# A change to a kernel

A Trainium2 kernel in raw Bass. Each change is traced through the code before it is run; then its result is given, and at the end why.

## The inputs

From the reference program:

~~~python
kernel_name = 'mk_audio_tower_d2_tok_audfeat1024_r4_10583d'
~~~

The reference program's inputs, by name, type and shape:

~~~text
x: float32 [64, 64, 256]
L0_tok_W1: float32 [1024, 256]
L0_tok_b1: float32 [256]
L0_tok_W2: float32 [256, 256]
L0_tok_b2: float32 [256]
L0_attn_w_q: float32 [256, 256]
L0_attn_w_k: float32 [256, 256]
L0_attn_w_v: float32 [256, 256]
L0_attn_w_o: float32 [256, 256]
L0_ffn_w_gate: float32 [256, 8]
L0_ffn_w_expert: float32 [256, 256]
L0_ffn_b_expert: float32 [256]
L1_attn_phazor_real: float32 [256]
L1_attn_phazor_imag: float32 [256]
L1_attn_phazor_init_real: float32 [256]
L1_attn_phazor_init_imag: float32 [256]
L1_attn_last_conv_real: float32 [256]
L1_attn_last_conv_imag: float32 [256]
L1_ffn_Wg: float32 [256, 8]
L1_ffn_W1: float32 [8, 256, 512]
L1_ffn_W2: float32 [8, 256, 512]
L1_ffn_W3: float32 [8, 512, 256]
~~~

## The kernel

This version passes the check below. Parts that the changes do not touch are left out, as marked.

~~~python
from contextlib import ExitStack
import concourse.bass as bass
from concourse import mybir
F32 = mybir.dt.float32
BF16 = mybir.dt.bfloat16
I32 = mybir.dt.int32
ALU = mybir.AluOpType
ACT = mybir.ActivationFunctionType
AX = mybir.AxisListType.X
def audio_tower_kernel(
    nc, x, W1, b1, W2, b2, w_q, w_k, w_v, w_o, w_gate, w_expert, b_expert,
    ph_re, ph_im, pi_re, pi_im, lc_re, lc_im, Wg, M1, M2, M3, out,
):
    P = 128
    B, V, T_IN = x.shape
    DM = W1.shape[1]
    CH = DM // P
    STRIDE = 8
    L = T_IN // STRIDE
    NTOK = B * L
    TILES = NTOK // P
    TS = 4
    STEPS = TILES // TS
    SB = B // STEPS
    SN = TS * P
    BT = P // L
    NH = 16
    HD = DM // NH
    DBLK = DM // 32
    VW = HD + 1
    E = w_gate.shape[1]
    DE = DM + E
    CAPACITY = 100
    HID = M1.shape[2]
    HC = HID // P
    EPS = 1e-5
    MAGIC = 12582912.0
    SLOTS = (2 * NTOK + E * (P - 1)) // P
    PEEL = 3
    assert L == 32 and BT == TS and HD == 16 and SLOTS % 2 == 1
    xs = nc.dram_tensor("mixture_rows_in", [NTOK, DM], F32, kind="Internal").ap()
    ys = nc.dram_tensor("mixture_rows_out", [2 * NTOK + SLOTS * P, DM], F32, kind="Internal").ap()
# ... lines 43 to 45 left out
    with ExitStack() as ctx:
        def sb(name, shape, dt=F32):
            return ctx.enter_context(nc.sbuf_tensor(name, shape, dt))
        def sem(name):
            return ctx.enter_context(nc.semaphore(name))
        def part(t, lo, n):
            a = t[:]
            if len(a.shape) > 2:
                a = a.rearrange(" ".join(["p"] + [f"d{i}" for i in range(len(a.shape) - 1)]) + " -> p ("
                                + " ".join(f"d{i}" for i in range(len(a.shape) - 1)) + ")")
            return a[:, lo:lo + n]
# ... lines 57 to 73 left out
        b2r = sb("b2r", [P, DM])
        WT = sb("WT", [P, CH, 4, DM], BF16)
        WE = sb("WE", [P, CH, DE])
        bE = sb("bE", [P, DE])
        Wgs = sb("Wgs", [P, CH, E])
        M1s = sb("M1s", [P, E, CH, HID])
        M2s = sb("M2s", [P, E, CH, HID])
        M3s = sb("M3s", [P, E, HC, DM])
        wm = sb("wm", [P, 4])
        wmi = sb("wmi", [P, 4])
        wsum = sb("wsum", [P, 4])
        H = sb("H", [P, TILES, DM])
        EO = sb("EO", [P, TILES, DE])
# ... lines 87 to 94 left out
        QT = sb("QT", [P, TS, DBLK, 32])
        KT = sb("KT", [P, TS, DBLK, 64])
        Eb = sb("Eb", [P, 2, NH, 32])
        PT = sb("PT", [P, 2, NH, 32])
        O = sb("O", [P, TS, DM])
# ... lines 100 to 105 left out
        wraw = part(KT, 0, 4 * CH * DM).rearrange("p (w n) -> p w n", w=4)
        wter = PT[:].rearrange("p a h k -> p (a h k)").bitcast(BF16).rearrange("p (w c n) -> p w c n", w=4, c=CH)
        RT = part(qtok, 0, CH * SN)
# ... lines 109 to 124 left out
        def stats(n):
            return {k: sb(f"{k}_{n}", s) for k, s in dict(
                st=[P, TS, 6], mv=[P, TS, 2], ve=[P, TS], rstd=[P, TS], bs=[P, 2, TS], bv=[P, 2, TS], bve=[P, TS],
                rsb=[P, TS], am=[P, TS], sa=[P, TS], s=[P, TS], sw=[P, 4, TS]).items()}
        SB1, SD, SE = stats("in"), stats("att"), stats("ssm")
        SR = SB1
# ... lines 131 to 133 left out
        sv = sb("sv", [P, 20, CH])
        CT = sb("CT", [P, CH, L + 1])
        ST = sb("ST", [P, CH, L + 1])
# ... lines 137 to 150 left out
        psum = ctx.enter_context(nc.psum_tensor("psum", [P, 8, 512], F32))
        bank = [psum[:, i, :] for i in range(8)]
        def banks(i):
            return psum[:, i:i + 2, :].rearrange("p a b -> p (a b)")
        d_w1, d_x0, d_x1, d_w2, d_b, d_att, d_we = (
            sem(n) for n in "d_w1 d_x0 d_x1 d_w2 d_b d_att d_we".split())
# ... lines 157 to 159 left out
            sem(n) for n in "d_slot0 d_slot1 d_ys0 d_ys1".split())
        g_const, g_pow, g_ui, g_uc = (
            sem(n) for n in "g_const g_pow g_ui g_uc".split())
        v_chain, v_h, v_ask, v_y, v_xq, v_ob, v_oq = (
            sem(n) for n in "v_chain v_h v_ask v_y v_xq v_ob v_oq".split())
        v_hd, v_x2, v_sc, v_qk, v_sub, v_pt, v_o = (
            sem(n) for n in "v_hd v_x2 v_sc v_qk v_sub v_pt v_o".split())
        v_wabs, v_wt, a_xc, v_ur, v_yc, a_x4n, v_mask = (
            sem(n) for n in "v_wabs v_wt a_xc v_ur v_yc a_x4n v_mask".split())
        v_mask2, v_exp_no, v_exp, v_act, v_xx, v_eo = (
            sem(n) for n in "v_mask2 v_exp_no v_exp v_act v_xx v_eo".split())
        v_hfin, v_ra = (
            sem(n) for n in "v_hfin v_ra".split())
        p_wsum, p_wt, p_l1, p_l2, p_bv, p_xt, p_qkv = (
            sem(n) for n in "p_wsum p_wt p_l1 p_l2 p_bv p_xt p_qkv".split())
        p_s, p_pv, p_ob, p_ot, p_o, p_x2, p_e = (
            sem(n) for n in "p_s p_pv p_ob p_ot p_o p_x2 p_e".split())
# ... lines 177 to 182 left out
        a_x2, a_x3, a_x4, a_lg, a_gate, a_r, a_xr = (
            sem(n) for n in "a_x2 a_x3 a_x4 a_lg a_gate a_r a_xr".split())
        a_sil, a_at, a_y = (
            sem(n) for n in "a_sil a_at a_y".split())
        v_nm, v_uim = (sem(n) for n in "v_nm v_uim".split())
        d_back = [sem(f"d_back{t}") for t in range(STEPS)]
        v_hot, v_row, v_src, g_tile, a_part, p_tab = (
            sem(n) for n in "v_hot v_row v_src g_tile a_part p_tab".split())
        block = ctx.enter_context(nc.Block())
        def wait(eng, s, n):
            if n > 0:
                eng.wait_ge(s, n)
        def done(slot, lag):
            return max(0, min(STEPS, slot - lag + 1))
        def step_of(slot, lag):
            i = slot - lag
            return i if 0 <= i < STEPS else None
        A_LAG, B_LAG, C_LAG, D_LAG = 0, 1, 2, 3
        SLOTS_OF_STEPS = STEPS + D_LAG
        N_LAG, S_LAG, R_LAG, L_LAG = 0, 1, 2, 3
        @block.sync
        def _(sp):
            w1_v = W1.rearrange("(v s r) d -> s v r d", s=2, r=STRIDE)
            xv = x.rearrange("b v t -> v b t")
            def load_x(i):
                s_x = (d_x0, d_x1)[i % 2]
                sp.dma_start(xin[0:64, i % 2], xv[:, SB * i:SB * (i + 1), :]).then_inc(s_x, 16)
                sp.dma_start(xin[64:128, i % 2, :, 0:T_IN - STRIDE],
                             xv[:, SB * i:SB * (i + 1), STRIDE:T_IN]).then_inc(s_x, 16)
# ... lines 212 to 220 left out
            sp.dma_start(WE[:, :, DM:], w_gate.rearrange("(c p) d -> p c d", p=P)).then_inc(d_we, 16)
            sp.dma_start(Wgs[:], Wg.rearrange("(c p) d -> p c d", p=P)).then_inc(d_we, 16)
            for i in range(2, STEPS):
                sp.wait_ge(p_l1, CH * (i - 1))
                load_x(i)
            sp.wait_ge(g_const, 22)
            for i in range(STEPS):
                sp.wait_ge(a_qkv, TS * (i + 1))
                if i > 0:
                    sp.wait_ge(p_pv, BT * i)
# ... lines 231 to 255 left out
        def _(pool):
# ... lines 257 to 259 left out
            for t, v in ((ident_b, 0.0), (ident, 0.0), (tri_b, 1.0), (batch_mean, 1.0 / L), (ones_e, 1.0),
                         (ones, 1.0), (ones_b, 1.0), (mhalf, -0.5), (reset_t, 1.0)):
                gp.memset(t[:], v).then_inc(g_const, 1)
            gp.memset(bE[:, DM:], 0.0).then_inc(g_const, 1)
            gp.iota(rank_w[:], pattern=[[-1, E]], base=E, channel_multiplier=0,
                    allow_small_or_imprecise_dtypes=True).then_inc(g_const, 1)
            gp.iota(slot_no[:], pattern=[[1, SLOTS]], base=0, channel_multiplier=0,
                    allow_small_or_imprecise_dtypes=True).then_inc(g_const, 1)
            pool.wait_ge(g_const, 13)
            for t in (ident_b, ident):
                gp.affine_select(out=t[:], in_=t[:], compare_op=ALU.not_equal, fill=1.0, base=0,
                                 pattern=[[-1, P]], channel_multiplier=1).then_inc(g_const, 1)
            gp.affine_select(out=tri_b[:], in_=tri_b[:], compare_op=ALU.is_ge, fill=0.0, base=0,
                             pattern=[[1, P]], channel_multiplier=-1).then_inc(g_const, 1)
            bm = batch_mean[:].rearrange("p (a b) -> p a b", b=L)
            gp.affine_select(out=bm, in_=bm, compare_op=ALU.is_ge, fill=0.0, base=0,
                             pattern=[[-L, BT], [0, L]], channel_multiplier=1).then_inc(g_const, 1)
            pool.wait_ge(g_const, 17)
            gp.affine_select(out=bm, in_=bm, compare_op=ALU.is_ge, fill=0.0, base=L - 1,
                             pattern=[[L, BT], [0, L]], channel_multiplier=-1).then_inc(g_const, 1)
            gp.memset(reset_t[:, :, 0:1], 0.0).then_inc(g_const, 1)
            gp.memset(ktok[:], 0.0).then_inc(g_const, 1)
            gp.memset(vtok[:], 1.0).then_inc(g_const, 1)
# ... lines 283 to 290 left out
            def power(dst, src):
                asked[0] += 1
                pool.wait_ge(v_ask, asked[0])
                gp.tensor_tensor(dst, src, mhalf[:, 0:src.shape[-1]], ALU.pow).then_inc(g_pow, 1)
            power(sv[:, 3, :], sv[:, 2, :])
            for slot in range(SLOTS_OF_STEPS):
                if step_of(slot, D_LAG) is not None:
                    power(SD["rsb"][:], SD["bve"][:])
                if step_of(slot, B_LAG) is not None:
                    power(SB1["rstd"][:], SB1["ve"][:])
                    power(SB1["rsb"][:], SB1["bve"][:])
                if step_of(slot, D_LAG) is not None:
                    power(SD["rstd"][:], SD["ve"][:])
            def cbl(u):
                return u.rearrange("p (c b l) -> p c b l", c=CH, l=L)
            def table(a):
                return a.rearrange("p c (a l) -> p c a l", a=1).to_broadcast([P, CH, SB, L])
# ... lines 308 to 332 left out
            def fetch(j):
                wait(pool, p_xr, j - 1)
                gp.indirect_dma_start(xrow[:, j % 2, :], None, xs,
                                      bass.IndirectOffsetOnAxis(ap=src_i[:, j:j + 1], axis=0)
                                      ).then_inc((d_slot0, d_slot1)[j % 2], 16)
            def deliver(j):
                pool.wait_ge(a_y, j + 1)
                gp.indirect_dma_start(ys, bass.IndirectOffsetOnAxis(ap=dst_i[:, j:j + 1], axis=0),
                                      yrow[:, j % 2, :], None).then_inc((d_ys0, d_ys1)[j % 2], 16)
# ... lines 342 to 348 left out
        def _(act):
            a = nc.scalar
            def pad(i):
                act.wait_ge((d_x0, d_x1)[i % 2], 32 * (i // 2 + 1))
                a.activation(xin[64:128, i % 2, :, T_IN - STRIDE:T_IN],
                             xin[64:128, i % 2, :, T_IN - STRIDE - 1:T_IN - STRIDE].to_broadcast([64, SB, STRIDE]),
                             ACT.Copy).then_inc(a_pad, 1)
            for n, v in enumerate((ph_re, ph_im, pi_re, pi_im, lc_re, lc_im)):
                act.dma_start(vec[:, n, :], v.rearrange("(c p) -> p c", p=P),
                              allow_slow_non_contiguous=True).then_inc(d_vec, 16)
            act.dma_start(b1c[:], b1.rearrange("(c p) -> p c", p=P), allow_slow_non_contiguous=True).then_inc(d_b, 16)
            act.dma_start(b2r[:], b2.partition_broadcast(P)).then_inc(d_b, 16)
            act.dma_start(bE[:, 0:DM], b_expert.partition_broadcast(P)).then_inc(d_b, 16)
            pad(0)
            act.wait_ge(v_exp, 1)
            a.activation(sv[:, 4, :], sv[:, 5, :], ACT.Exp, scale=-1.0).then_inc(a_r, 1)
            for c in range(CH):
                act.wait_ge(p_wt, c + 1)
# ... lines 367 to 369 left out
            def exps(i, batches):
                for b in batches:
                    act.wait_ge(v_sub, BT * i + b + 1)
                    a.activation(Eb[:, b % 2], Eb[:, b % 2], ACT.Exp).then_inc(a_exp, 1)
            for slot in range(SLOTS_OF_STEPS):
# ... lines 375 to 379 left out
                        a.activation(h1T[:, c, :], bank[c], ACT.Relu, bias=b1c[:, c:c + 1]).then_inc(a_h1, 1)
                    if iA + 1 < STEPS:
                        pad(iA + 1)
                if iD is not None:
                    act.wait_ge(p_ot, iD + 1)
                    wait(act, p_o, TS * iD)
                    a.activation(oqT[:].rearrange("p c n -> p (c n)"), bank[3].bitcast(BF16), ACT.Copy).then_inc(a_ot, 1)
                if iB is not None:
                    act.wait_ge(p_xt, iB + 1)
# ... lines 389 to 392 left out
                if iB is not None:
                    act.wait_ge(v_sc, iB + 1)
                    wait(act, v_qk, iB)
                    wait(act, d_vp, 16 * BT * TS * iB)
                    if iB == 0:
                        act.wait_ge(g_const, 21)
                    for t in range(TS):
                        act.wait_ge(p_qkv, TS * iB + t + 1)
                        qk = bank[(3, 5)[t % 2]]
# ... lines 402 to 409 left out
                if iD is not None:
                    act.wait_ge(p_x2, iD + 1)
                    wait(act, v_xq, done(slot, B_LAG))
                    a.activation(xT.rearrange("p c n -> p (c n)"), banks(0), ACT.Copy).then_inc(a_x2, 1)
                if iC is not None:
                    exps(iC, range(2, BT))
            act.wait_ge(v_xx, 1)
            a.activation(ra[:, 5], ra[:, 3], ACT.Exp).then_inc(a_gate, 1)
            norms = [0]
            def norm(S, i, rows, signal):
                norms[0] += 1
                act.wait_ge(v_nm, norms[0])
                for t in range(TS):
                    r = a.activation(rows(t), H[:, TS * i + t, :], ACT.Identity, bias=S["am"][:, t:t + 1],
                                     scale=S["rstd"][:, t:t + 1])
                r.then_inc(signal, 1)
# ... lines 426 to 444 left out
            def slot_rows(j, u):
                act.wait_ge(p_xr, j + 1)
                a.activation(xrT[:, u].rearrange("p c n -> p (c n)"), bank[u][:, 0:DM], ACT.Copy).then_inc(a_xr, 1)
            def slot_silu(j, u):
                act.wait_ge(p_up_h, j + 1)
                a.activation(sil[:, u, :], bank[2], ACT.Silu).then_inc(a_sil, 1)
            def slot_act(j, u):
                act.wait_ge(p_at, j + 1)
                a.activation(actT[:, u].rearrange("p c n -> p (c n)"), bank[4 + u], ACT.Copy).then_inc(a_at, 1)
            def slot_out(j, u, stored):
                act.wait_ge(p_dn, j + 1)
                if stored is not None:
                    act.wait_ge((d_ys0, d_ys1)[u], stored)
                a.activation(yrow[:, u, :], bank[6 + u][:, 0:DM], ACT.Copy).then_inc(a_y, 1)
            def slot_step(j, u, stored):
                slot_act(j, u)
                if not isinstance(j, int) or j + 2 < SLOTS:
                    slot_rows(j + 2, u)
                if not isinstance(j, int) or j + 1 < SLOTS:
                    slot_silu(j + 1, 1 - u)
                slot_out(j, u, stored)
# ... lines 466 to 476 left out
        def _(dve):
            v = nc.vector
            chain = [0]
            def ln(ins):
                chain[0] += 1
                ins.then_inc(v_chain, 1)
            def own():
                dve.wait_ge(v_chain, chain[0])
            asked = [0]
            def ask(ins):
                asked[0] += 1
                ins.then_inc(v_ask, 1)
            def answered(later=0):
                dve.wait_ge(g_pow, asked[0] - later)
# ... lines 491 to 518 left out
            ln(v.tensor_tensor(t[15], t[13], t[13], ALU.mult))
            own()
            ask(v.tensor_tensor(t[2], t[14], t[15], ALU.add))
            answered()
            ln(v.memset(CT[:, :, 0:1], 1.0))
            ln(v.memset(ST[:, :, 0:1], 0.0))
            one = lambda a_: a_.rearrange("p (c a) -> p c a", a=1)
# ... lines 526 to 560 left out
            own()
            dve.wait_ge(a_r, 1)
            ln(v.tensor_tensor(t[18], t[14], t[4], ALU.mult))
            ln(v.scalar_tensor_tensor(t[19], t[16], -1.0, t[4], ALU.mult, ALU.mult))
            dve.wait_ge(p_wsum, 1)
            ln(v.tensor_scalar(wm[:], bank[6][:, 0:4], 1.0 / (DM * DM), 1e-5, ALU.mult, ALU.max))
            own()
            ln(v.reciprocal(wmi[:], wm[:]))
            own()
            for w in range(4):
                ln(v.tensor_scalar(wraw[:, w, :], wraw[:, w, :], wmi[:, w:w + 1], MAGIC, ALU.mult, ALU.add))
            own()
            allw = wraw.rearrange("p w n -> p (w n)")
            ln(v.tensor_scalar(allw, allw, MAGIC, 1.0, ALU.subtract, ALU.min))
            own()
            v.tensor_scalar(wter.rearrange("p w c n -> p (w c n)"), allw, -1.0, None, ALU.max).then_inc(v_wt, 1)
            def norm_stats(S, rows):
                for t_ in range(TS):
                    ln(v.bn_stats(S["st"][:, t_, :], rows(t_)))
                own()
                for t_ in range(TS):
                    ln(v.bn_aggr(S["mv"][:, t_, :], S["st"][:, t_, :]))
                own()
            def ask_rstd(S):
                ask(v.tensor_scalar(S["ve"][:], S["mv"][:, :, 1], EPS, None, ALU.add))
            def minus_mean(S):
                v.scalar_tensor_tensor(S["am"][:], S["mv"][:, :, 0], -1.0, S["rstd"][:], ALU.mult, ALU.mult
                                       ).then_inc(v_nm, 1)
            def scales(S, rows, weights):
                ln(v.tensor_reduce(S["am"][:], rows, AX, ALU.max, apply_absolute_value=True))
                answered()
                own()
                ln(v.tensor_tensor(S["am"][:], S["am"][:], S["rsb"][:], ALU.mult))
                own()
                ln(v.tensor_scalar(S["sa"][:], S["am"][:], 1e-5, 1.0 / 127.0, ALU.max, ALU.mult))
                own()
                ln(v.reciprocal(S["s"][:], S["sa"][:]))
                for n_, (w_, extra) in enumerate(weights):
                    ln(v.tensor_scalar(S["sw"][:, n_, :], S["sa"][:], wm[:, w_:w_ + 1], extra, ALU.mult, ALU.mult))
                own()
                ln(v.tensor_tensor(S["s"][:], S["s"][:], S["rsb"][:], ALU.mult))
                own()
            def minus_max(i, b):
                m = mx[:, b % 2, :]
                s_ = bank[b % 2].rearrange("p (h k) -> p h k", k=32)
                dve.wait_ge(p_s, BT * i + b + 1)
                ln(v.tensor_reduce(m, s_, AX, ALU.max))
                own()
                wait(dve, v_pt, BT * i + b - 1)
                v.tensor_tensor(Eb[:, b % 2], s_, m.rearrange("p (h a) -> p h a", a=1).to_broadcast([P, NH, 32]),
                                ALU.subtract).then_inc(v_sub, 1)
            def turn(i, b):
                dve.wait_ge(a_exp, BT * i + b + 1)
                wait(dve, p_pv, BT * i + b - 1)
                v.transpose(PT[:, b % 2].rearrange("p h k -> p (h k)"), Eb[:, b % 2].rearrange("p h k -> p (h k)")
                            ).then_inc(v_pt, 1)
            for slot in range(SLOTS_OF_STEPS):
                iA, iB, iC, iD = (step_of(slot, lag) for lag in (A_LAG, B_LAG, C_LAG, D_LAG))
                if iD is not None:
                    norm_stats(SD, lambda t_: O[:, t_, :])
                    mean, var = SD["mv"][:, :, 0], SD["mv"][:, :, 1]
                    ln(v.tensor_copy(SD["bs"][:, 0, :], mean))
                    ln(v.tensor_tensor(SD["st"][:, :, 0], mean, mean, ALU.mult))
                    own()
                    v.tensor_tensor(SD["bs"][:, 1, :], SD["st"][:, :, 0], var, ALU.add).then_inc(v_ob, 1)
                if iB is not None:
                    i = iB
                    dve.wait_ge(v_h, TS * (i + 1))
                    wait(dve, p_e, TS * done(slot - 1, D_LAG))
                    norm_stats(SB1, lambda t_: H[:, TS * i + t_, :])
                if iD is not None:
                    dve.wait_ge(p_ob, iD + 1)
                    ln(v.tensor_copy(SD["bv"][:].rearrange("p a t -> p (a t)"), bank[3][:, 0:2 * TS]))
                    own()
# ... lines 635 to 639 left out
                    ask(v.tensor_scalar(SD["bve"][:], e2, 0.0, EPS, ALU.max, ALU.add))
                    for t_ in range(TS):
                        ln(v.tensor_scalar(O[:, t_, :], O[:, t_, :], mu[:, t_:t_ + 1], None, ALU.subtract))
                    own()
                    scales(SD, O[:], [(3, 1.0)])
                    for t_ in range(TS):
                        ln(v.tensor_scalar(O[:, t_, :], O[:, t_, :], SD["s"][:, t_:t_ + 1], MAGIC, ALU.mult, ALU.add))
                    own()
                    wait(dve, p_ot, iD)
                    v.tensor_scalar(oq[:], O[:], MAGIC, 127.0, ALU.subtract, ALU.min).then_inc(v_oq, 1)
                if iB is not None:
                    ask_rstd(SB1)
                    answered()
                    mean, var, r_ = SB1["mv"][:, :, 0], SB1["mv"][:, :, 1], SB1["rstd"]
                    ln(v.tensor_tensor(SB1["bs"][:, 1, :], var, r_[:], ALU.mult))
                    own()
                    v.tensor_tensor(SB1["bs"][:, 0, :], SB1["bs"][:, 1, :], r_[:], ALU.mult).then_inc(v_y, 1)
                    for t_ in range(TS):
                        ln(v.tensor_scalar(x1[:, t_, :], H[:, TS * iB + t_, :], mean[:, t_:t_ + 1], r_[:, t_:t_ + 1],
                                           ALU.subtract, ALU.mult))
# ... lines 660 to 670 left out
                if iC is not None:
                    minus_max(iC, 0)
                    minus_max(iC, 1)
                if iA is not None:
                    dve.wait_ge(d_b, 48)
                    for t_ in range(TS):
                        dve.wait_ge(p_l2, TS * iA + 2 * (t_ // 2) + 2)
                        v.tensor_tensor(H[:, TS * iA + t_, :], bank[6 + t_ // 2][:, DM * (t_ % 2):DM * (t_ % 2 + 1)],
                                        b2r[:], ALU.add).then_inc(v_h, 1)
                if iC is not None:
                    turn(iC, 0)
                    turn(iC, 1)
# ... lines 683 to 698 left out
                        r = v.tensor_scalar(O[:, t_, :], H[:, TS * iD + t_, :], SD["mv"][:, t_, 0:1],
                                            SD["rstd"][:, t_:t_ + 1], ALU.subtract, ALU.mult)
# ... lines 701 to 704 left out
                if iB is not None:
# ... lines 706 to 709 left out
                    v.transpose(QT[:].rearrange("p t n k -> p (t n k)"), qtok[:].rearrange("p t d -> p (t d)"))
                    v.transpose(KT[:].rearrange("p t n k -> p (t n k)"),
                                ktok[:].rearrange("p t n a b d -> p (t n a b d)")).then_inc(v_qk, 1)
                if iD is not None:
                    for t_ in range(TS):
                        dve.wait_ge(p_e, TS * iD + t_ + 1)
                        v.tensor_tensor(EO[:, TS * iD + t_, :], bank[6 + t_ % 2][:, 0:DE], bE[:], ALU.add
                                        ).then_inc(v_eo, 1)
                if iC is not None:
                    dve.wait_ge(p_pv, BT * (iC + 1))
                    wait(dve, p_x2, done(slot, D_LAG))
                    HB = NH // 4
                    rows = [bank[2 + k][:, 0:HB * TS * VW].rearrange("p (h t n) -> p h t n", h=HB, t=TS)
# ... lines 723 to 734 left out
            def best(logits, m, tie, oh, s1_, s2_):
                ln(v.tensor_reduce(m, logits, AX, ALU.max))
                own()
                ln(v.tensor_tensor(s1_, logits, te(m), ALU.is_equal))
                own()
                ln(v.tensor_tensor(s2_, s1_, rw, ALU.mult))
                own()
                ln(v.tensor_reduce(tie, s2_, AX, ALU.max))
                own()
                ln(v.tensor_tensor(oh, s2_, te(tie), ALU.is_equal))
                own()
# ... lines 746 to 755 left out
                ln(v.tensor_tensor(ra[:, 7], bank[6][:, 0:TILES * E].rearrange("p (t e) -> p t e", e=E),
                                   ct.rearrange("p e t -> p t e"), ALU.add))
                own()
            dve.wait_ge(v_eo, TILES)
            dve.wait_ge(v_pt, BT * STEPS)
            dve.wait_ge(g_const, 21)
            ln(v.tensor_copy(lg[:], EO[:, :, DM:DE]))
            own()
            best(lg[:], rs[:, 0, :], rs[:, 1, :], ra[:, 0], ra[:, 1], ra[:, 2])
# ... lines 765 to 777 left out
            ln(v.reciprocal(rs[:, 6, :], rs[:, 5, :]))
            own()
            ln(v.tensor_tensor(rs[:, 7, :], rs[:, 6, :], rs[:, 2, :], ALU.mult))
            ln(v.memset(RT, 0.0))
            own()
            rt = RT.rearrange("p (c b l) -> p c b l", c=CH, l=L)
            for c in range(CH):
                ln(v.tensor_scalar(rt[:, c, :, 1:L], rt[:, c, :, 1:L], t[4][:, c:c + 1], None, ALU.add))
            own()
            cbl = lambda a_: a_.rearrange("p (c b l) -> p c b l", c=CH, l=L)
            tab = lambda a_: a_.rearrange("p c (a l) -> p c a l", a=1).to_broadcast([P, CH, SB, L])
            for slot in range(STEPS + R_LAG):
# ... lines 790 to 908 left out
            def slot_gate(j, u):
                dve.wait_ge(a_sil, j + 1)
                dve.wait_ge(p_up_g, j + 1)
                v.tensor_tensor(sil[:, u, :], sil[:, u, :], bank[3], ALU.mult).then_inc(v_act, 1)
# ... lines 913 to 926 left out
        def _(pe):
            mm = nc.tensor.matmul
            tr = nc.tensor.transpose
            def layer1(i, c):
                if c == 0:
                    if i == 0:
                        pe.wait_ge(d_w1, 32)
                    pe.wait_ge(a_pad, i + 1)
                    pe.wait_ge((d_x0, d_x1)[i % 2], 32 * (i // 2 + 1))
                wait(pe, a_h1, CH * (i - 1) + c + 1)
                wait(pe, v_sub, BT * done(i - 1, C_LAG))
                wait(pe, a_x2, done(i - 1, D_LAG))
                for r in range(STRIDE):
                    last = mm(bank[c], W1s[:, r, P * c:P * (c + 1)],
                              xin[:, i % 2].rearrange("p b (l s) -> p b l s", s=STRIDE)[:, :, :, r],
                              start=(r == 0), stop=(r == STRIDE - 1))
                last.then_inc(p_l1, 1)
            def layer2(i, slot):
                pe.wait_ge(a_h1, CH * (i + 1))
                if i == 0:
                    pe.wait_ge(d_w2, 16)
                    pe.wait_ge(v_wt, 1)
                wait(pe, v_h, TS * i)
                wait(pe, v_eo, TS * done(slot - 1, D_LAG))
                for t in range(TS):
                    for c in range(CH):
                        last = mm(bank[6 + t // 2][:, DM * (t % 2):DM * (t % 2 + 1)], h1T[:, c, P * t:P * (t + 1)],
                                  W2s[:, c, :], start=(c == 0), stop=(c == CH - 1))
                    last.then_inc(p_l2, 1)
            def scores(i, slot, batches):
                pe.wait_ge(v_qk, i + 1)
                pe.wait_ge(a_h1, CH * done(slot, A_LAG))
                wait(pe, a_x2, done(slot - 1, D_LAG))
                for b in batches:
                    wait(pe, v_sub, BT * i + b - 1)
                    for n in range(DBLK):
                        for t in range(TS):
                            last = mm(bank[b % 2][32 * t:32 * t + 32, 64 * n:64 * n + 64],
                                      QT[32 * b:32 * b + 32, t, n, :], KT[32 * b:32 * b + 32, t, n, :],
                                      start=True, stop=True)
                    last.then_inc(p_s, 1)
            def values(i, slot, batches):
                pe.wait_ge(d_vp, 16 * BT * TS * (i + 1))
                wait(pe, a_qkv, TS * done(slot, B_LAG))
                for b in batches:
                    pe.wait_ge(v_pt, BT * i + b + 1)
                    for h in range(NH):
                        w = TS * VW
                        last = mm(bank[2 + h // 4][32 * b:32 * b + 32, w * (h % 4):w * (h % 4 + 1)],
                                  PT[:, b % 2, h, :], Vx[:, b, :, h, :], start=True, stop=True)
                    last.then_inc(p_pv, 1)
            for slot in range(SLOTS_OF_STEPS):
# ... lines 979 to 981 left out
                elif iC is not None:
                    scores(iC, slot, range(0, 2))
                if iA == 0:
                    pe.wait_ge(g_const, 21)
                    pe.wait_ge(v_wabs, 1)
                    mm(bank[6][:, 0:4], ones[:], wsum[:], start=True, stop=True).then_inc(p_wsum, 1)
                if iD is not None:
                    pe.wait_ge(v_ob, iD + 1)
                    pe.wait_ge(v_o, done(slot - 1, C_LAG))
                    mm(bank[3][:, 0:2 * TS], batch_mean[:], SD["bs"][:].rearrange("p a t -> p (a t)"),
                       start=True, stop=True).then_inc(p_ob, 1)
                if iB is not None:
                    pe.wait_ge(v_y, iB + 1)
                    wait(pe, v_o, done(slot - 1, C_LAG))
                    mm(bank[2][:, 0:TS], batch_mean[:], SB1["bs"][:, 0, :], start=True, stop=True).then_inc(p_bv, 1)
                if iA is not None:
                    layer1(iA, 1)
                if iA == 0:
                    pe.wait_ge(v_wt, 1)
                    for c in range(CH):
                        for w in range(4):
# ... lines 1003 to 1023 left out
                    last.then_inc(p_xt, 1)
                if iD is not None:
                    pe.wait_ge(a_ot, iD + 1)
                    wait(pe, v_h, TS * done(slot, A_LAG))
                    wait(pe, v_eo, TS * done(slot - 1, D_LAG))
                    for t in range(TS):
                        for c in range(CH):
                            last = mm(bank[6 + t // 2][:, DM * (t % 2):DM * (t % 2 + 1)], oqT[:, c, P * t:P * (t + 1)],
# ... lines 1032 to 1061 left out
                if iD is not None:
                    pe.wait_ge(a_x2, iD + 1)
                    if iD == 0:
                        pe.wait_ge(d_we, 48)
                    pe.wait_ge(v_hd, iD + 1)
                    for t in range(TS):
                        wait(pe, v_eo, TS * iD + t - 1)
                        for c in range(CH):
                            last = mm(bank[6 + t % 2][:, 0:DE], xT[:, c, P * t:P * (t + 1)], WE[:, c, :],
                                      start=(c == 0), stop=(c == CH - 1))
                        last.then_inc(p_e, 1)
            def places(ready, signal):
                pe.wait_ge(ready, 1)
                mk = mask_b[:].rearrange("p t e -> p (t e)")
                mm(bank[6][:, 0:TILES * E], tri_b[:], mk, start=True, stop=True)
                mm(bank[7][:, 0:TILES * E], ones_b[:], mk, start=True, stop=True).then_inc(signal, 1)
            pe.wait_ge(v_eo, TILES)
            places(v_mask, p_cum)
            for slot in range(STEPS + L_LAG):
                iN, iS, iR, iL = (step_of(slot, lag) for lag in (N_LAG, S_LAG, R_LAG, L_LAG))
# ... lines 1082 to 1121 left out
            def slot_rows(j, u, loads):
                pe.wait_ge(slot_in[u], loads)
                for c in range(CH):
                    last = tr(bank[u][:, P * c:P * (c + 1)], xrow[:, u, P * c:P * (c + 1)], ident[:])
                last.then_inc(p_xr, 1)
            def slot_up(j, u):
                e = pe.value_load(exi[0:1, bass.ds(j, 1)], min_val=0, max_val=E - 1)
                pe.wait_ge(a_xr, j + 1)
                for w, z, signal in ((M1s, bank[2], p_up_h), (M2s, bank[3], p_up_g)):
                    for c in range(CH):
                        last = mm(z, xrT[:, u, c, :], w[:, bass.ds(e, 1), c, :].rearrange("p a h -> p (a h)"),
                                  start=(c == 0), stop=(c == CH - 1))
                    last.then_inc(signal, 1)
            def slot_act(j, u):
                pe.wait_ge(v_act, j + 1)
                for c in range(HC):
                    last = tr(bank[4 + u][:, P * c:P * (c + 1)], sil[:, u, P * c:P * (c + 1)], ident[:])
                last.then_inc(p_at, 1)
            def slot_down(j, u):
                e = pe.value_load(exi[0:1, bass.ds(j, 1)], min_val=0, max_val=E - 1)
                pe.wait_ge(a_at, j + 1)
                if not (isinstance(j, int) and j < 2):
                    pe.wait_ge(a_y, j - 1)
                for c in range(HC):
                    last = mm(bank[6 + u][:, 0:DM], actT[:, u, c, :],
                              M3s[:, bass.ds(e, 1), c, :].rearrange("p a d -> p (a d)"),
                              start=(c == 0), stop=(c == HC - 1))
                last.then_inc(p_dn, 1)
            def slot_step(j, u, loads):
                slot_act(j, u)
                if not isinstance(j, int) or j + 2 < SLOTS:
                    slot_rows(j + 2, u, loads)
                if not isinstance(j, int) or j + 1 < SLOTS:
                    slot_up(j + 1, 1 - u)
                slot_down(j, u)
# ... lines 1157 to 1166 left out
_INS = ['x', 'L0_tok_W1', 'L0_tok_b1', 'L0_tok_W2', 'L0_tok_b2', 'L0_attn_w_q', 'L0_attn_w_k', 'L0_attn_w_v',
# ... lines 1168 to 1170 left out
_OUTS = [((64, 32, 256), 'float32')]
def kernel(**inputs):
# ... lines 1173 to 1178 left out
    for name in _INS:
        a = _np.ascontiguousarray(inputs[name])
        arrays[f"in_{name}_dram"] = a
        args.append(nc.dram_tensor(f"in_{name}_dram", a.shape, _mybir.dt.from_np(a.dtype), kind="ExternalInput").ap())
    for i, (shape, dtype) in enumerate(_OUTS):
        dt = _mybir.dt.from_np(_np.dtype(dtype))
        args.append(nc.dram_tensor(f"out_{i}_dram", shape, dt, kind="ExternalOutput").ap())
# ... lines 1186 to 1190 left out
~~~

## The check

Each version is built for the chip and then run in the instruction-level simulator with its race detector on. The run must end, and the outputs must be finite and agree with the reference within bounds. A version can fail by a data race, a semaphore race, a deadlock, NaN or inf, wrong values, a read of memory that it has not written, or a refusal by the build. The simulator fills memory that was never written with NaN and refuses most reads of bytes that still belong to an earlier tile. The race detector takes semaphore waits and drains, with what follows from them, as order. Queue order serves between TensorE's matmuls and transposes, except in the row-tile case below; on another engine it does not order a compute instruction's write after an earlier compute instruction's read, whatever the distance. It also counts as data races, when nothing orders them, two engines on one PSUM bank and 32-partition quadrant, reads included; two matmuls from different row tiles of one tiling mode into one bank and quadrant; and two Pool instructions in which different Q7 cores both read or both write the same 16 partitions, the cores being counted from each operand's start partition. A wait on an engine's compute instruction covers its earlier compute instructions. Most reads of SBUF or PSUM bytes last written under another tensor's name are refused, padding included.

## Change 1, to the kernel above

~~~diff
--- before.py
+++ after.py
@@ -74,7 +74,7 @@
         b2r = sb("b2r", [P, DM])
         WT = sb("WT", [P, CH, 4, DM], BF16)
         WE = sb("WE", [P, CH, DE])
-        bE = sb("bE", [P, DE])
+        bE = sb("bE", [P, DM])
         Wgs = sb("Wgs", [P, CH, E])
         M1s = sb("M1s", [P, E, CH, HID])
         M2s = sb("M2s", [P, E, CH, HID])
@@ -160,14 +160,14 @@
             sem(n) for n in "d_slot0 d_slot1 d_ys0 d_ys1".split())
         g_const, g_pow, g_ui, g_uc = (
             sem(n) for n in "g_const g_pow g_ui g_uc".split())
-        v_chain, v_h, v_ask, v_y, v_xq, v_ob, v_oq = (
-            sem(n) for n in "v_chain v_h v_ask v_y v_xq v_ob v_oq".split())
+        v_chain, g_h, v_ask, v_y, v_xq, v_ob, v_oq = (
+            sem(n) for n in "v_chain g_h v_ask v_y v_xq v_ob v_oq".split())
         v_hd, v_x2, v_sc, v_qk, v_sub, v_pt, v_o = (
             sem(n) for n in "v_hd v_x2 v_sc v_qk v_sub v_pt v_o".split())
         v_wabs, v_wt, a_xc, v_ur, v_yc, a_x4n, v_mask = (
             sem(n) for n in "v_wabs v_wt a_xc v_ur v_yc a_x4n v_mask".split())
-        v_mask2, v_exp_no, v_exp, v_act, v_xx, v_eo = (
-            sem(n) for n in "v_mask2 v_exp_no v_exp v_act v_xx v_eo".split())
+        v_mask2, v_exp_no, v_exp, v_act, v_xx, g_eo = (
+            sem(n) for n in "v_mask2 v_exp_no v_exp v_act v_xx g_eo".split())
         v_hfin, v_ra = (
             sem(n) for n in "v_hfin v_ra".split())
         p_wsum, p_wt, p_l1, p_l2, p_bv, p_xt, p_qkv = (
@@ -184,7 +184,7 @@
             sem(n) for n in "a_x2 a_x3 a_x4 a_lg a_gate a_r a_xr".split())
         a_sil, a_at, a_y = (
             sem(n) for n in "a_sil a_at a_y".split())
-        v_nm, v_uim = (sem(n) for n in "v_nm v_uim".split())
+        v_nm, v_uim, g_rt, a_h, a_eo = (sem(n) for n in "v_nm v_uim g_rt a_h a_eo".split())
         d_back = [sem(f"d_back{t}") for t in range(STEPS)]
         v_hot, v_row, v_src, g_tile, a_part, p_tab = (
             sem(n) for n in "v_hot v_row v_src g_tile a_part p_tab".split())
@@ -223,7 +223,7 @@
             for i in range(2, STEPS):
                 sp.wait_ge(p_l1, CH * (i - 1))
                 load_x(i)
-            sp.wait_ge(g_const, 22)
+            sp.wait_ge(g_const, 21)
             for i in range(STEPS):
                 sp.wait_ge(a_qkv, TS * (i + 1))
                 if i > 0:
@@ -260,12 +260,11 @@
             for t, v in ((ident_b, 0.0), (ident, 0.0), (tri_b, 1.0), (batch_mean, 1.0 / L), (ones_e, 1.0),
                          (ones, 1.0), (ones_b, 1.0), (mhalf, -0.5), (reset_t, 1.0)):
                 gp.memset(t[:], v).then_inc(g_const, 1)
-            gp.memset(bE[:, DM:], 0.0).then_inc(g_const, 1)
             gp.iota(rank_w[:], pattern=[[-1, E]], base=E, channel_multiplier=0,
                     allow_small_or_imprecise_dtypes=True).then_inc(g_const, 1)
             gp.iota(slot_no[:], pattern=[[1, SLOTS]], base=0, channel_multiplier=0,
                     allow_small_or_imprecise_dtypes=True).then_inc(g_const, 1)
-            pool.wait_ge(g_const, 13)
+            pool.wait_ge(g_const, 12)
             for t in (ident_b, ident):
                 gp.affine_select(out=t[:], in_=t[:], compare_op=ALU.not_equal, fill=1.0, base=0,
                                  pattern=[[-1, P]], channel_multiplier=1).then_inc(g_const, 1)
@@ -274,7 +273,7 @@
             bm = batch_mean[:].rearrange("p (a b) -> p a b", b=L)
             gp.affine_select(out=bm, in_=bm, compare_op=ALU.is_ge, fill=0.0, base=0,
                              pattern=[[-L, BT], [0, L]], channel_multiplier=1).then_inc(g_const, 1)
-            pool.wait_ge(g_const, 17)
+            pool.wait_ge(g_const, 16)
             gp.affine_select(out=bm, in_=bm, compare_op=ALU.is_ge, fill=0.0, base=L - 1,
                              pattern=[[L, BT], [0, L]], channel_multiplier=-1).then_inc(g_const, 1)
             gp.memset(reset_t[:, :, 0:1], 0.0).then_inc(g_const, 1)
@@ -294,13 +293,33 @@
                 gp.tensor_tensor(dst, src, mhalf[:, 0:src.shape[-1]], ALU.pow).then_inc(g_pow, 1)
             power(sv[:, 3, :], sv[:, 2, :])
             for slot in range(SLOTS_OF_STEPS):
-                if step_of(slot, D_LAG) is not None:
+                iA, iB, iC, iD = (step_of(slot, lag) for lag in (A_LAG, B_LAG, C_LAG, D_LAG))
+                if iB is not None:
+                    power(SB1["rstd"][:], SB1["ve"][:])
+                if iD is not None:
                     power(SD["rsb"][:], SD["bve"][:])
-                if step_of(slot, B_LAG) is not None:
-                    power(SB1["rstd"][:], SB1["ve"][:])
+                if iB is not None:
                     power(SB1["rsb"][:], SB1["bve"][:])
-                if step_of(slot, D_LAG) is not None:
+                if iA is not None:
+                    pool.wait_ge(a_h, iA + 1)
+                    rows = H[:, TS * iA:TS * (iA + 1), :]
+                    gp.tensor_tensor(rows, rows, b2r[:].rearrange("p (t d) -> p t d", t=1).to_broadcast([P, TS, DM]),
+                                     ALU.add).then_inc(g_h, 1)
+                if iD is not None:
                     power(SD["rstd"][:], SD["ve"][:])
+                    pool.wait_ge(a_eo, TS * (iD + 1))
+                    rows = EO[:, TS * iD:TS * (iD + 1), 0:DM]
+                    gp.tensor_tensor(rows, rows, bE[:].rearrange("p (t d) -> p t d", t=1).to_broadcast([P, TS, DM]),
+                                     ALU.add).then_inc(g_eo, 1)
+                if slot == STEPS + B_LAG:
+                    pool.wait_ge(v_qk, STEPS)
+                    pool.wait_ge(a_r, 1)
+                    gp.memset(RT, 0.0).then_inc(g_rt, 1)
+                    pool.wait_ge(g_rt, 1)
+                    rt = RT.rearrange("p (c b l) -> p c b l", c=CH, l=L)
+                    for c in range(CH):
+                        gp.tensor_scalar(rt[:, c, :, 1:L], rt[:, c, :, 1:L], sv[:, 4, c:c + 1], None, ALU.add
+                                         ).then_inc(g_rt, 1)
             def cbl(u):
                 return u.rearrange("p (c b l) -> p c b l", c=CH, l=L)
             def table(a):
@@ -358,7 +377,7 @@
                               allow_slow_non_contiguous=True).then_inc(d_vec, 16)
             act.dma_start(b1c[:], b1.rearrange("(c p) -> p c", p=P), allow_slow_non_contiguous=True).then_inc(d_b, 16)
             act.dma_start(b2r[:], b2.partition_broadcast(P)).then_inc(d_b, 16)
-            act.dma_start(bE[:, 0:DM], b_expert.partition_broadcast(P)).then_inc(d_b, 16)
+            act.dma_start(bE[:], b_expert.partition_broadcast(P)).then_inc(d_b, 16)
             pad(0)
             act.wait_ge(v_exp, 1)
             a.activation(sv[:, 4, :], sv[:, 5, :], ACT.Exp, scale=-1.0).then_inc(a_r, 1)
@@ -380,6 +399,12 @@
                         a.activation(h1T[:, c, :], bank[c], ACT.Relu, bias=b1c[:, c:c + 1]).then_inc(a_h1, 1)
                     if iA + 1 < STEPS:
                         pad(iA + 1)
+                if iA is not None:
+                    for k in range(2):
+                        act.wait_ge(p_l2, TS * iA + 2 * (k + 1))
+                        r = a.activation(H[:, TS * iA + 2 * k:TS * iA + 2 * k + 2, :].rearrange("p t d -> p (t d)"),
+                                         bank[6 + k], ACT.Copy)
+                    r.then_inc(a_h, 1)
                 if iD is not None:
                     act.wait_ge(p_ot, iD + 1)
                     wait(act, p_o, TS * iD)
@@ -395,7 +420,7 @@
                     wait(act, v_qk, iB)
                     wait(act, d_vp, 16 * BT * TS * iB)
                     if iB == 0:
-                        act.wait_ge(g_const, 21)
+                        act.wait_ge(g_const, 20)
                     for t in range(TS):
                         act.wait_ge(p_qkv, TS * iB + t + 1)
                         qk = bank[(3, 5)[t % 2]]
@@ -413,6 +438,10 @@
                     a.activation(xT.rearrange("p c n -> p (c n)"), banks(0), ACT.Copy).then_inc(a_x2, 1)
                 if iC is not None:
                     exps(iC, range(2, BT))
+                if iD is not None:
+                    for t in range(TS):
+                        act.wait_ge(p_e, TS * iD + t + 1)
+                        a.activation(EO[:, TS * iD + t, :], bank[6 + t % 2][:, 0:DE], ACT.Copy).then_inc(a_eo, 1)
             act.wait_ge(v_xx, 1)
             a.activation(ra[:, 5], ra[:, 3], ACT.Exp).then_inc(a_gate, 1)
             norms = [0]
@@ -519,6 +548,18 @@
             ln(v.tensor_tensor(t[15], t[13], t[13], ALU.mult))
             own()
             ask(v.tensor_tensor(t[2], t[14], t[15], ALU.add))
+            dve.wait_ge(p_wsum, 1)
+            ln(v.tensor_scalar(wm[:], bank[6][:, 0:4], 1.0 / (DM * DM), 1e-5, ALU.mult, ALU.max))
+            own()
+            ln(v.reciprocal(wmi[:], wm[:]))
+            own()
+            for w in range(4):
+                ln(v.tensor_scalar(wraw[:, w, :], wraw[:, w, :], wmi[:, w:w + 1], MAGIC, ALU.mult, ALU.add))
+            own()
+            allw = wraw.rearrange("p w n -> p (w n)")
+            ln(v.tensor_scalar(allw, allw, MAGIC, 1.0, ALU.subtract, ALU.min))
+            own()
+            v.tensor_scalar(wter.rearrange("p w c n -> p (w c n)"), allw, -1.0, None, ALU.max).then_inc(v_wt, 1)
             answered()
             ln(v.memset(CT[:, :, 0:1], 1.0))
             ln(v.memset(ST[:, :, 0:1], 0.0))
@@ -562,18 +603,6 @@
             dve.wait_ge(a_r, 1)
             ln(v.tensor_tensor(t[18], t[14], t[4], ALU.mult))
             ln(v.scalar_tensor_tensor(t[19], t[16], -1.0, t[4], ALU.mult, ALU.mult))
-            dve.wait_ge(p_wsum, 1)
-            ln(v.tensor_scalar(wm[:], bank[6][:, 0:4], 1.0 / (DM * DM), 1e-5, ALU.mult, ALU.max))
-            own()
-            ln(v.reciprocal(wmi[:], wm[:]))
-            own()
-            for w in range(4):
-                ln(v.tensor_scalar(wraw[:, w, :], wraw[:, w, :], wmi[:, w:w + 1], MAGIC, ALU.mult, ALU.add))
-            own()
-            allw = wraw.rearrange("p w n -> p (w n)")
-            ln(v.tensor_scalar(allw, allw, MAGIC, 1.0, ALU.subtract, ALU.min))
-            own()
-            v.tensor_scalar(wter.rearrange("p w c n -> p (w c n)"), allw, -1.0, None, ALU.max).then_inc(v_wt, 1)
             def norm_stats(S, rows):
                 for t_ in range(TS):
                     ln(v.bn_stats(S["st"][:, t_, :], rows(t_)))
@@ -625,9 +654,16 @@
                     v.tensor_tensor(SD["bs"][:, 1, :], SD["st"][:, :, 0], var, ALU.add).then_inc(v_ob, 1)
                 if iB is not None:
                     i = iB
-                    dve.wait_ge(v_h, TS * (i + 1))
+                    dve.wait_ge(g_h, i + 1)
                     wait(dve, p_e, TS * done(slot - 1, D_LAG))
                     norm_stats(SB1, lambda t_: H[:, TS * i + t_, :])
+                    ask_rstd(SB1)
+                    def batch_var(later=0):
+                        answered(later)
+                        ln(v.tensor_tensor(SB1["bs"][:, 1, :], SB1["mv"][:, :, 1], SB1["rstd"][:], ALU.mult))
+                        own()
+                        v.tensor_tensor(SB1["bs"][:, 0, :], SB1["bs"][:, 1, :], SB1["rstd"][:], ALU.mult
+                                        ).then_inc(v_y, 1)
                 if iD is not None:
                     dve.wait_ge(p_ob, iD + 1)
                     ln(v.tensor_copy(SD["bv"][:].rearrange("p a t -> p (a t)"), bank[3][:, 0:2 * TS]))
@@ -640,6 +676,8 @@
                     ask(v.tensor_scalar(SD["bve"][:], e2, 0.0, EPS, ALU.max, ALU.add))
                     for t_ in range(TS):
                         ln(v.tensor_scalar(O[:, t_, :], O[:, t_, :], mu[:, t_:t_ + 1], None, ALU.subtract))
+                    if iB is not None:
+                        batch_var(later=1)
                     own()
                     scales(SD, O[:], [(3, 1.0)])
                     for t_ in range(TS):
@@ -648,12 +686,9 @@
                     wait(dve, p_ot, iD)
                     v.tensor_scalar(oq[:], O[:], MAGIC, 127.0, ALU.subtract, ALU.min).then_inc(v_oq, 1)
                 if iB is not None:
-                    ask_rstd(SB1)
-                    answered()
-                    mean, var, r_ = SB1["mv"][:, :, 0], SB1["mv"][:, :, 1], SB1["rstd"]
-                    ln(v.tensor_tensor(SB1["bs"][:, 1, :], var, r_[:], ALU.mult))
-                    own()
-                    v.tensor_tensor(SB1["bs"][:, 0, :], SB1["bs"][:, 1, :], r_[:], ALU.mult).then_inc(v_y, 1)
+                    mean, r_ = SB1["mv"][:, :, 0], SB1["rstd"]
+                    if iD is None:
+                        batch_var()
                     for t_ in range(TS):
                         ln(v.tensor_scalar(x1[:, t_, :], H[:, TS * iB + t_, :], mean[:, t_:t_ + 1], r_[:, t_:t_ + 1],
                                            ALU.subtract, ALU.mult))
@@ -671,12 +706,6 @@
                 if iC is not None:
                     minus_max(iC, 0)
                     minus_max(iC, 1)
-                if iA is not None:
-                    dve.wait_ge(d_b, 48)
-                    for t_ in range(TS):
-                        dve.wait_ge(p_l2, TS * iA + 2 * (t_ // 2) + 2)
-                        v.tensor_tensor(H[:, TS * iA + t_, :], bank[6 + t_ // 2][:, DM * (t_ % 2):DM * (t_ % 2 + 1)],
-                                        b2r[:], ALU.add).then_inc(v_h, 1)
                 if iC is not None:
                     turn(iC, 0)
                     turn(iC, 1)
@@ -710,11 +739,6 @@
                     v.transpose(QT[:].rearrange("p t n k -> p (t n k)"), qtok[:].rearrange("p t d -> p (t d)"))
                     v.transpose(KT[:].rearrange("p t n k -> p (t n k)"),
                                 ktok[:].rearrange("p t n a b d -> p (t n a b d)")).then_inc(v_qk, 1)
-                if iD is not None:
-                    for t_ in range(TS):
-                        dve.wait_ge(p_e, TS * iD + t_ + 1)
-                        v.tensor_tensor(EO[:, TS * iD + t_, :], bank[6 + t_ % 2][:, 0:DE], bE[:], ALU.add
-                                        ).then_inc(v_eo, 1)
                 if iC is not None:
                     dve.wait_ge(p_pv, BT * (iC + 1))
                     wait(dve, p_x2, done(slot, D_LAG))
@@ -756,9 +780,9 @@
                 ln(v.tensor_tensor(ra[:, 7], bank[6][:, 0:TILES * E].rearrange("p (t e) -> p t e", e=E),
                                    ct.rearrange("p e t -> p t e"), ALU.add))
                 own()
-            dve.wait_ge(v_eo, TILES)
+            dve.wait_ge(g_eo, STEPS)
             dve.wait_ge(v_pt, BT * STEPS)
-            dve.wait_ge(g_const, 21)
+            dve.wait_ge(g_const, 20)
             ln(v.tensor_copy(lg[:], EO[:, :, DM:DE]))
             own()
             best(lg[:], rs[:, 0, :], rs[:, 1, :], ra[:, 0], ra[:, 1], ra[:, 2])
@@ -778,12 +802,8 @@
             ln(v.reciprocal(rs[:, 6, :], rs[:, 5, :]))
             own()
             ln(v.tensor_tensor(rs[:, 7, :], rs[:, 6, :], rs[:, 2, :], ALU.mult))
-            ln(v.memset(RT, 0.0))
-            own()
-            rt = RT.rearrange("p (c b l) -> p c b l", c=CH, l=L)
-            for c in range(CH):
-                ln(v.tensor_scalar(rt[:, c, :, 1:L], rt[:, c, :, 1:L], t[4][:, c:c + 1], None, ALU.add))
-            own()
+            own()
+            dve.wait_ge(g_rt, 1 + CH)
             cbl = lambda a_: a_.rearrange("p (c b l) -> p c b l", c=CH, l=L)
             tab = lambda a_: a_.rearrange("p c (a l) -> p c a l", a=1).to_broadcast([P, CH, SB, L])
             for slot in range(STEPS + R_LAG):
@@ -946,8 +966,8 @@
                 if i == 0:
                     pe.wait_ge(d_w2, 16)
                     pe.wait_ge(v_wt, 1)
-                wait(pe, v_h, TS * i)
-                wait(pe, v_eo, TS * done(slot - 1, D_LAG))
+                wait(pe, a_h, i)
+                wait(pe, a_eo, TS * done(slot - 1, D_LAG))
                 for t in range(TS):
                     for c in range(CH):
                         last = mm(bank[6 + t // 2][:, DM * (t % 2):DM * (t % 2 + 1)], h1T[:, c, P * t:P * (t + 1)],
@@ -982,7 +1002,7 @@
                 elif iC is not None:
                     scores(iC, slot, range(0, 2))
                 if iA == 0:
-                    pe.wait_ge(g_const, 21)
+                    pe.wait_ge(g_const, 20)
                     pe.wait_ge(v_wabs, 1)
                     mm(bank[6][:, 0:4], ones[:], wsum[:], start=True, stop=True).then_inc(p_wsum, 1)
                 if iD is not None:
@@ -990,12 +1010,12 @@
                     pe.wait_ge(v_o, done(slot - 1, C_LAG))
                     mm(bank[3][:, 0:2 * TS], batch_mean[:], SD["bs"][:].rearrange("p a t -> p (a t)"),
                        start=True, stop=True).then_inc(p_ob, 1)
+                if iA is not None:
+                    layer1(iA, 1)
                 if iB is not None:
                     pe.wait_ge(v_y, iB + 1)
                     wait(pe, v_o, done(slot - 1, C_LAG))
                     mm(bank[2][:, 0:TS], batch_mean[:], SB1["bs"][:, 0, :], start=True, stop=True).then_inc(p_bv, 1)
-                if iA is not None:
-                    layer1(iA, 1)
                 if iA == 0:
                     pe.wait_ge(v_wt, 1)
                     for c in range(CH):
@@ -1024,8 +1044,8 @@
                     last.then_inc(p_xt, 1)
                 if iD is not None:
                     pe.wait_ge(a_ot, iD + 1)
-                    wait(pe, v_h, TS * done(slot, A_LAG))
-                    wait(pe, v_eo, TS * done(slot - 1, D_LAG))
+                    wait(pe, a_h, done(slot, A_LAG))
+                    wait(pe, a_eo, TS * done(slot - 1, D_LAG))
                     for t in range(TS):
                         for c in range(CH):
                             last = mm(bank[6 + t // 2][:, DM * (t % 2):DM * (t % 2 + 1)], oqT[:, c, P * t:P * (t + 1)],
@@ -1065,7 +1085,7 @@
                         pe.wait_ge(d_we, 48)
                     pe.wait_ge(v_hd, iD + 1)
                     for t in range(TS):
-                        wait(pe, v_eo, TS * iD + t - 1)
+                        wait(pe, a_eo, TS * iD + t - 1)
                         for c in range(CH):
                             last = mm(bank[6 + t % 2][:, 0:DE], xT[:, c, P * t:P * (t + 1)], WE[:, c, :],
                                       start=(c == 0), stop=(c == CH - 1))
@@ -1075,7 +1095,7 @@
                 mk = mask_b[:].rearrange("p t e -> p (t e)")
                 mm(bank[6][:, 0:TILES * E], tri_b[:], mk, start=True, stop=True)
                 mm(bank[7][:, 0:TILES * E], ones_b[:], mk, start=True, stop=True).then_inc(signal, 1)
-            pe.wait_ge(v_eo, TILES)
+            pe.wait_ge(g_eo, STEPS)
             places(v_mask, p_cum)
             for slot in range(STEPS + L_LAG):
                 iN, iS, iR, iL = (step_of(slot, lag) for lag in (N_LAG, S_LAG, R_LAG, L_LAG))
~~~

### Trace

**Step 1. The diff in order.**
- `bE` shrinks from [P, DE] to [P, DM].
- Semaphores: `v_h`→`g_h`, `v_eo`→`g_eo`. New ones are `g_rt`, `a_h`, `a_eo`.
- `sp`: `g_const` 22→21.
- Pool setup: the `bE[:, DM:]` memset goes; waits 13→12 and 17→16.
- Pool loop: power order changes; it adds `b2r` into H, `bE` into EO, and builds RT (in `qtok`).
- ACT: whole-`bE` DMA, H copy from banks 6/7, `g_const` 21→20, EO copy from `bank[6 + t % 2]`.
- DVE: the weight block (`wm`, `wraw`, `wter`, `v_wt`) moves above the first `answered()`. SB1's rstd request and `batch_var` move up. The H, EO and RT writes go. Waits become `g_h`, `g_eo`, `g_rt`, `g_const` 20.
- PE: waits become `a_h`, `a_eo`, `g_eo`, `g_const` 20; `layer1(iA, 1)` moves ahead of the `p_bv` matmul.

**Step 2. Does `g_const` still count right?** The old wait of 13 covered nine memsets, one bE memset, two iotas and one unprinted increment. Now there are 12. Three affine selects and one on `bm` reach 16. One more select and three memsets reach 20, formerly 21. One unprinted increment explains sp's 22→21. Every constant falls by one. The bytes that were zeroed in `bE` are no longer read: the Pool add covers `0:DM` only, and the gate columns of EO come from ACT's copy unchanged, equal to adding zero.

**Step 3. Who orders the DMAs of `b2r` and `bE` before Pool reads them?** The removed DVE block held `dve.wait_ge(d_b, 48)`. Pool waits `a_h` and `a_eo`. ACT raises `a_h` after its Relu with `bias=b1c`, which also needs `d_b`. Three DMAs share `d_b`, so only 48 proves that `b1c` landed; the Trainium skill (DMA page) says intermediate values do not tell which bytes have. The ACT wait itself is in an omitted line. The passing ACT Relu supports 48 there, and Pool inherits it through `a_h`.

**Step 4. Can the moved weight block deadlock at start?** DVE now waits `p_wsum` 1 before the first `answered()`. PE first does `layer1(0,0)`, needing `a_pad` 1, `d_w1`, `d_x0`. ACT issues `pad(0)` before `act.wait_ge(v_exp, 1)`, so that is met. PE then needs `g_const` 20, raised by Pool before `power`, and `v_wabs`, raised in omitted lines. If that increment lay after the new place, DVE would wait for ever. No printed line shows it there. After `p_wsum`, `layer1(0,1)` and `v_wt` follow, DVE goes on to `answered()`, and ACT serves `p_wt`.

The `own()` calls between reads and writes travel with the block, and `wter` is written after `allw` is done. The pow on `t[2]` touches `sv` and the constant `mhalf` only.

**Step 5. Do power requests match?** In slot 3, if all lags are active, DVE asks SB1.ve, SD.bve, SB1.bve (partly omitted), SD.ve. Pool serves SB1.rstd, SD.rsb, SB1.rsb, SD.rstd. In slot 1, both sides do SB1.rstd, SB1.rsb. In slots STEPS+1 and STEPS+2, only SD.rsb, SD.rstd. They match.
`batch_var(later=1)` waits `asked - 1`, which is exactly SB1.rstd, since SD.bve was asked after it. `scales(SD)` then waits for the full count. With iD None, `batch_var()` uses later 0. `var` from SB1 is no longer bound; no printed line after it uses it.

**Step 6. Overwrites of SB1 fields.** Pool writes SB1.rstd of a slot after the ask from DVE, which follows DVE's earlier readers. DVE rewrites `bs` only in the next slot, after the previous `p_bv` result has been used in that flow. PE reads after `v_y`, and the `own()` between `bs[:,1]` and `bs[:,0]` is kept.

**Step 7. The H path.** PE `layer2(i)` raises `p_l2` four times. ACT waits 4i+2 then 4i+4, copying bank 6 then bank 7 (512 floats each, two tiles). For i=0: 2 and 4. The single `a_h` on the second copy covers the first. PE's next `layer2` waits `a_h` i; the output projection waits `a_h` done(slot, A). So no PE write meets an ACT read of the same bank. Pool waits `a_h` iA+1, adds in place and raises `g_h`; DVE waits `g_h` i+1. Shapes are [P,4,256] on both sides, in SBUF, legal for Pool.

**Step 8. Can ACT's new wait on `p_l2` close a cycle?** ACT waits it before `a_ot`. The PE projection that needs `a_ot` also needs `a_h` of this slot, so layer2 comes before it. Layer2 needs `a_h1` (already issued by ACT), the previous `a_h` and, for i=0, `d_w2` and `v_wt`. The PE order of `p_ot`, `p_xt` and layer2 is partly omitted; nothing printed makes it need `a_ot` first. Pool's H add sits before SD.rstd; DVE may stand at that answer while Pool waits `a_h`, but SB1.rsb was answered before it, so `v_xq` is not blocked.

**Step 9. `p_bv` after `layer1(iA,1)`.** That layer1 waits `a_h1` 2(i-1)+2, `v_sub` and `a_x2` of earlier slots only. It writes bank 1; `p_bv` writes bank 2. No current-slot value is needed, so no cycle.

**Step 10. The EO path.** PE's tile t waits `a_eo` 4·iD+t-1, meaning tile t-2 in the same bank has been copied: t=2 needs 4·iD+1, t=3 needs 4·iD+2. ACT copies after `exps(iC, range(2, BT))`. Those need `v_sub`, fed by scores; the PE's `p_e` loop stands last in its slot, so scores come first. Pool waits `a_eo` 4(iD+1), after all four. DVE's `g_eo` STEPS also covers the gate columns, by Pool's wait. PE `places` writes banks 6/7 after `g_eo` STEPS, hence after the last ACT read.

**Step 11. Waits lost on DVE.** `p_l2` protected DVE's first `turn` into PT, whose bytes held `wter` for PE. In slot 1 DVE waits `g_h` 1, which follows `a_h`, `p_l2` and thus the earlier PE transposes. Writes of QT and KT come after all `p_s` of iC. The `p_x2` and `p_pv` waits stay printed. No orphan shows.

**Step 12. RT on Pool.** The branch runs at slot STEPS+1, which exists since there are STEPS+3. `v_qk` STEPS follows the last transpose reading `qtok`; ACT's writes precede that. RT takes CH·512 = 1024 floats, all of `qtok` [P,4,256]. The memset raises `g_rt` to 1, Pool waits 1, and two disjoint in-place adds reach 3 = 1+CH. DVE waits that before using RT. The scalar `sv[:, 4, c]` is guarded by `a_r`. Same start partitions, so each Q7 core keeps its own lanes. Other aliases of `qtok` would be in omitted lines.

**Step 13. Weighing.** No printed line gives a fault. The riskiest new access is Pool's read of `b2r` and `bE`, closed by `pool.wait_ge(a_h, iA + 1)` behind ACT's own need for `d_b`. The place of the `v_wabs` increment is the remaining chance of a hang. The forecast is a pass.

Verdict before the run: it passes the check (chance of passing: 77 in 100).

### Result

The version passed the check.

## Why change 1 passed

A near version was refused by the build:

~~~text
ValueError: I-238 (InstTensorTensor): ins[0], tensor 'psum', is in PSUM, which the Pool engine (nc.gpsimd) cannot read or write, and the compiler refuses it. Issue this instruction on nc.vector or nc.scalar, or give it a tensor in SBUF
  line 1198, in kernel: audio_tower_kernel(nc, *args)
  line 255, in audio_tower_kernel: @block.gpsimd
  line 308, in _: gp.tensor_tensor(H[:, TS * iA + t, :], bank[6 + t // 2][:, DM * (t % 2):DM * (t % 2 + 1)],
~~~

From that version to this one (the hunks that bear on the fault; 9 others are left out):

~~~diff
--- before.py
+++ after.py
@@ -185,5 +185,5 @@
         a_sil, a_at, a_y = (
             sem(n) for n in "a_sil a_at a_y".split())
-        v_nm, v_uim, g_rt = (sem(n) for n in "v_nm v_uim g_rt".split())
+        v_nm, v_uim, g_rt, a_h, a_eo = (sem(n) for n in "v_nm v_uim g_rt a_h a_eo".split())
         d_back = [sem(f"d_back{t}") for t in range(STEPS)]
         v_hot, v_row, v_src, g_tile, a_part, p_tab = (
@@ -303,15 +302,14 @@
                     power(SB1["rsb"][:], SB1["bve"][:])
                 if iA is not None:
-                    pool.wait_ge(d_b, 48)
-                    for t in range(TS):
-                        pool.wait_ge(p_l2, TS * iA + 2 * (t // 2) + 2)
-                        gp.tensor_tensor(H[:, TS * iA + t, :], bank[6 + t // 2][:, DM * (t % 2):DM * (t % 2 + 1)],
-                                         b2r[:], ALU.add).then_inc(g_h, 1)
+                    pool.wait_ge(a_h, iA + 1)
+                    rows = H[:, TS * iA:TS * (iA + 1), :]
+                    gp.tensor_tensor(rows, rows, b2r[:].rearrange("p (t d) -> p t d", t=1).to_broadcast([P, TS, DM]),
+                                     ALU.add).then_inc(g_h, 1)
                 if iD is not None:
                     power(SD["rstd"][:], SD["ve"][:])
-                    for t in range(TS):
-                        pool.wait_ge(p_e, TS * iD + t + 1)
-                        gp.tensor_tensor(EO[:, TS * iD + t, :], bank[6 + t % 2][:, 0:DE], bE[:], ALU.add
-                                         ).then_inc(g_eo, 1)
+                    pool.wait_ge(a_eo, TS * (iD + 1))
+                    rows = EO[:, TS * iD:TS * (iD + 1), 0:DM]
+                    gp.tensor_tensor(rows, rows, bE[:].rearrange("p (t d) -> p t d", t=1).to_broadcast([P, TS, DM]),
+                                     ALU.add).then_inc(g_eo, 1)
                 if slot == STEPS + B_LAG:
                     pool.wait_ge(v_qk, STEPS)
@@ -402,4 +400,10 @@
                     if iA + 1 < STEPS:
                         pad(iA + 1)
+                if iA is not None:
+                    for k in range(2):
+                        act.wait_ge(p_l2, TS * iA + 2 * (k + 1))
+                        r = a.activation(H[:, TS * iA + 2 * k:TS * iA + 2 * k + 2, :].rearrange("p t d -> p (t d)"),
+                                         bank[6 + k], ACT.Copy)
+                    r.then_inc(a_h, 1)
                 if iD is not None:
                     act.wait_ge(p_ot, iD + 1)
@@ -435,4 +439,8 @@
                 if iC is not None:
                     exps(iC, range(2, BT))
+                if iD is not None:
+                    for t in range(TS):
+                        act.wait_ge(p_e, TS * iD + t + 1)
+                        a.activation(EO[:, TS * iD + t, :], bank[6 + t % 2][:, 0:DE], ACT.Copy).then_inc(a_eo, 1)
             act.wait_ge(v_xx, 1)
             a.activation(ra[:, 5], ra[:, 3], ACT.Exp).then_inc(a_gate, 1)
@@ -647,5 +655,5 @@
                 if iB is not None:
                     i = iB
-                    dve.wait_ge(g_h, TS * (i + 1))
+                    dve.wait_ge(g_h, i + 1)
                     wait(dve, p_e, TS * done(slot - 1, D_LAG))
                     norm_stats(SB1, lambda t_: H[:, TS * i + t_, :])
@@ -959,6 +967,6 @@
                     pe.wait_ge(d_w2, 16)
                     pe.wait_ge(v_wt, 1)
-                wait(pe, g_h, TS * i)
-                wait(pe, g_eo, TS * done(slot - 1, D_LAG))
+                wait(pe, a_h, i)
+                wait(pe, a_eo, TS * done(slot - 1, D_LAG))
                 for t in range(TS):
                     for c in range(CH):
@@ -1037,6 +1045,6 @@
                 if iD is not None:
                     pe.wait_ge(a_ot, iD + 1)
-                    wait(pe, g_h, TS * done(slot, A_LAG))
-                    wait(pe, g_eo, TS * done(slot - 1, D_LAG))
+                    wait(pe, a_h, done(slot, A_LAG))
+                    wait(pe, a_eo, TS * done(slot - 1, D_LAG))
                     for t in range(TS):
                         for c in range(CH):
@@ -1078,5 +1086,5 @@
                     pe.wait_ge(v_hd, iD + 1)
                     for t in range(TS):
-                        wait(pe, g_eo, TS * iD + t - 1)
+                        wait(pe, a_eo, TS * iD + t - 1)
                         for c in range(CH):
                             last = mm(bank[6 + t % 2][:, 0:DE], xT[:, c, P * t:P * (t + 1)], WE[:, c, :],
~~~

The easiest place to break was the split of the bias adds between engines. The matmul results lie in PSUM, and the Trainium skill's PSUM page says GpSimd can neither read nor write PSUM. Here ACT evacuates first, with `bank[6 + k], ACT.Copy` into H and `bank[6 + t % 2][:, 0:DE], ACT.Copy` into EO. Pool then runs `gp.tensor_tensor(rows, rows, b2r[:]...)` and the matching `bE` add, so every Pool operand is in SBUF.

The near version had Pool read `bank[6 + t // 2]` directly. The message refuses that line because `ins[0]`, tensor 'psum', is in PSUM. Its EO add from `bank[6 + t % 2]` had the same form, though the message names only the H add.

The copies need order too. `pool.wait_ge(a_h, iA + 1)` and `pool.wait_ge(a_eo, TS * (iD + 1))` place Pool after ACT. PE reuses the banks behind `wait(pe, a_h, i)` and the `a_eo` waits. DVE reads H behind `g_h` i + 1. The gate columns need no bias: ACT copies all DE columns and Pool adds only `0:DM`.

The trace in hindsight. The forecast was right. Step 7 decided it: H is copied by ACT and the Pool add is "in SBUF, legal for Pool"; step 10 followed the EO order but did not repeat the operand check. Recounted: `g_const` reaches 12, 16 and 20, RT is 1024 floats, `g_rt` ends at 3, and RT runs in slot 5 of 0 to 6. Step 3 (`d_b`), step 4 (`v_wabs`), step 8 (PE order), step 11 (PE transposes) and step 12 (ACT's writes to `qtok`) rested on left-out lines. The pass settles the doubts about `v_wabs` and the PE order as to a hang in the simulator, and shows no race reported on `b2r`, `bE` or `qtok`. Chip behaviour was not run.

To carry over. When elementwise work on matmul output moves to Pool, check that each operand is in SBUF, and that another engine's copy out of PSUM is awaited both by Pool and by the matmuls that reuse the bank.
